# A change to a kernel

A Trainium2 kernel in raw Bass. Each change is traced through the code before it is run; then its result is given, and at the end why.

## The inputs

From the reference program:

~~~python
kernel_name = 'mk_adj_ffn_d1_adj_r2_6f88b2'
~~~

The reference program's inputs, by name, type and shape:

~~~text
x: float32 [8, 1024, 128]
adj: float32 [1024, 1024]
L0_gnn_W1: float32 [256, 128]
L0_gnn_b1: float32 [256]
L0_gnn_g1: float32 [256]
L0_gnn_be1: float32 [256]
L0_gnn_W2: float32 [128, 256]
L0_gnn_b2: float32 [128]
L0_gnn_g2: float32 [128]
L0_gnn_be2: float32 [128]
L0_ffn_Wr: float32 [128, 8]
L0_ffn_W1s: float32 [128, 512]
L0_ffn_b1s: float32 [512]
L0_ffn_W2s: float32 [512, 128]
L0_ffn_b2s: float32 [128]
L0_ffn_W1p: float32 [8, 128, 512]
L0_ffn_b1p: float32 [8, 512]
L0_ffn_W2p: float32 [8, 512, 128]
L0_ffn_b2p: float32 [8, 128]
~~~

## The kernel

This version passes the check below. Parts that the changes do not touch are left out, as marked.

~~~python
import concourse.bass as bass
from concourse import mybir
from contextlib import ExitStack
P = 128
D = 128
NODES = 1024
BATCH = 8
TOK = BATCH * NODES
CH = NODES // P
BLK = TOK // P
H = 256
HG = H // P
F = 512
FC = F // P
E = 8
T = 512
NT = TOK // T
BT = T // P
HALVES = 2
HB = BLK // HALVES
HT = NT // HALVES
TR = 256
RB = TR // P
GB = 4
YR = 4
GH = HB // GB
TILES = (2 * TOK // HALVES + E * (TR - 1)) // TR
NR = HALVES * TILES
STEP = 1
XGROUPS = ((0, 2), (2, 4), (4, 6), (6, BATCH))
LATE = 34
SUM0 = 24
ROW = D + 2
SKIP = 1 << 20
WSCALE = 256.0
EPS = 1e-5
BIG = 3.0e38
VEC = dict(b1=(0, HG), g1=(2, HG), be1=(4, HG), b2=(6, 1), g2=(7, 1), be2=(8, 1), b1s=(9, FC), b1p=(13, E * FC))
NVEC = 13 + E * FC
def build(nc, x, adj, W1, b1, g1, be1, W2, b2, g2, be2, Wr, W1s, b1s, W2s, b2s, W1p, b1p, W2p, b2p, out):
    f32, f16, i32 = mybir.dt.float32, mybir.dt.float16, mybir.dt.int32
    ALU = mybir.AluOpType
    ACT = mybir.ActivationFunctionType
    AX = mybir.AxisListType
    ds = bass.ds
    def wait_alone(engine, semaphore, value, tick):
        engine.wait_ge(semaphore, value)
        engine.sem_inc(tick, 1)
    class Experts:
        def __init__(self, engine, table):
            self.engine, self.table = engine, table
            self.regs = [engine.alloc_register(f"expert{n}") for n in range(3)]
            self.later = [engine.alloc_register(f"later{n}") for n in range(2)]
        def fetch_first(self):
            for n in range(3):
                self.engine.reg_load(self.regs[n], self.table[0:1, n:n + 1])
        def fetch(self, g):
            self.engine.load(self.later, self.table[0:1, ds(g, 2)])
        def shift(self):
            self.engine.reg_mov(self.regs[0], self.regs[2])
            for n in range(2):
                self.engine.reg_mov(self.regs[n + 1], self.later[n])
        def of(self, n):
            return self.engine.snap(self.regs[n], min_val=0, max_val=E - 1)
    ctx = ExitStack()
    with ctx:
        def sb(name, cols, dt=f32, parts=P):
            return ctx.enter_context(nc.sbuf_tensor(name, [parts, cols], dt))
        def sem(name):
            return ctx.enter_context(nc.semaphore(name))
        xres = sb("xres", BLK * D)
        region1 = sb("region1", 16384)
        region2 = sb("region2", 16384)
        misc = sb("misc", HB * ROW)
        wprep = sb("wprep", 4096)
        r1h = region1[:, :].bitcast(f16)
        at_hi, at_lo = r1h[:, 0:8192], r1h[:, 8192:16384]
        xn_hi, xn_lo = r1h[:, 16384:24576], r1h[:, 24576:32768]
        wall = r1h[:, 0:(E + 1) * 2048]
        pay0 = region1[:, 9216:9216 + HB * ROW]
        ybuf = [region1[:, 13440 + 512 * u:13952 + 512 * u] for u in range(2)]
        b2p_raw = region1[0:2, 13440:13440 + E * D]
        b2p_hi = region1[0:2, 14464:14464 + E * D // 2].bitcast(f16)
        b2p_cut = region1[0:2, 15488:15488 + E * D // 2].bitcast(f16)
        adjn = region2[:, 0:8192]
        hpre = region2
        out2 = region2[:, 0:8192]
        r2h = region2[:, 8192:16384].bitcast(f16)
        xt_hi, xt_lo = r2h[:, 0:8192], r2h[:, 8192:16384]
        h32 = region2[:, 0:FC * T]
        fh = region2[:, 2048:6144].bitcast(f16)
        h_hi = [fh[:, 4096 * u:4096 * u + 2048] for u in range(2)]
        h_lo = [fh[:, 4096 * u + 2048:4096 * u + 4096] for u in range(2)]
        xr = [region2[:, 6144 + 320 * u:6144 + 320 * u + RB * ROW] for u in range(2)]
        yr = [region2[:, 6784 + 256 * u:7040 + 256 * u] for u in range(2)]
        xrh = region2[:, 7296:7808].bitcast(f16)
        xr_hi = [xrh[:, 512 * u:512 * u + 256] for u in range(2)]
        xr_lo = [xrh[:, 512 * u + 256:512 * u + 512] for u in range(2)]
        rdest = [region2[:, 7824 + 8 * u:7824 + 8 * u + RB].bitcast(i32) for u in range(2)]
        xnf = misc[:, 0:1024]
        aggf = [misc[:, 1024 + 512 * u:1536 + 512 * u] for u in range(2)]
        mh = misc[:, 2048:3072].bitcast(f16)
        agg_hi = [mh[:, 1024 * u:1024 * u + 512] for u in range(2)]
        agg_lo = [mh[:, 1024 * u + 512:1024 * u + 1024] for u in range(2)]
        dinvrow = misc[:, 3072:4096]
        diagd = misc[:, 1024:2048]
        junk = misc[:, 0:1024]
        junkd = misc[:, 2048:2176]
        hr = [misc[:, 1024 * u:1024 * u + 1024] for u in range(2)]
        mc = misc[:, 2048:4096].bitcast(f16)
        hr_hi = [mc[:, 2048 * u:2048 * u + 1024] for u in range(2)]
        hr_lo = [mc[:, 2048 * u + 1024:2048 * u + 2048] for u in range(2)]
        pay1 = misc[:, 0:HB * ROW]
        pay = [pay0, pay1]
        yload = [[misc[:, (2 * w + k) * GB * D:(2 * w + k + 1) * GB * D] for k in range(2)] for w in range(YR)]
        wraw = [wprep[:, 1024 * u:1024 * u + 1024] for u in range(2)]
        wph = wprep[:, 2048:4096].bitcast(f16)
        wcut = [wph[:, 2048 * u:2048 * u + 2048] for u in range(2)]
        rt = [wprep[:, 256 * n:256 * n + 256] for n in range(16)]
        ident = sb("ident_sb", P)
        onesf = sb("onesf", P)
        ones16 = sb("ones16", P, f16)
        before16 = sb("before16", P, f16)
        gw1 = sb("gw1", HG * D)
        gw2 = sb("gw2", H)
        w1t_hi, w1t_lo = sb("w1t_hi", H, f16), sb("w1t_lo", H, f16)
        w2t_hi, w2t_lo = sb("w2t_hi", H, f16), sb("w2t_lo", H, f16)
        vrows = sb("vrows", P)
        vec = sb("vec", NVEC)
        wr_sb = sb("wr_sb", E)
        wr_hi, wr_lo = sb("wr_hi", E, f16), sb("wr_lo", E, f16)
        b2s_raw = sb("b2s_raw", D, parts=2)
        b2s_cut, b2s_hi = (gw1[0:2, n * D // 2:(n + 1) * D // 2].bitcast(f16) for n in range(2))
        st = sb("st", BLK * 6)
        st_bn = sb("st_bn", HG * NT * 6)
        msum, rstd = sb("msum", BLK), sb("rstd", BLK)
        mean = sb("mean", BLK)
        ids = sb("ids", BLK, i32)
        tails = sb("tails", NR * RB * 2)
        second = [sb(f"second{s}", HB * 2) for s in range(HALVES)]
        sdiff, sm2 = sb("sdiff", BLK), sb("sm2", BLK)
        mhalf = sb("mhalf", BLK)
        csum = sb("csum", CH)
        rsum, diag, dinv = sb("rsum", CH), sb("diag", CH), sb("dinv", CH)
        bnm = sb("bnm", 2 * HG)
        bna, bnc = sb("bna", 4), sb("bnc", 4)
        bnv = sb("bnv", 4)
        desc8 = sb("desc8", E)
        tile_at = sb("tile_at", TILES)
        ones_hb = sb("ones_hb", HB)
        trash = sb("trash", RB * ROW)
        idx = [sb(f"idx{k}", BLK, i32) for k in range(2)]
        tile_f = sb("tile_f", TILES)
        tile_e = sb("tile_e", NR + 1, i32)
        small = [sb(f"small{n}", E) for n in range(4)]
        small_i = sb("small_i", E, i32)
        bank = [ctx.enter_context(nc.psum_tensor(f"bank{n}", [P, 512], f32)) for n in range(8)]
        wsc = nc.dram_tensor("weights_cut", (E + 1, P, 2048), f16, kind="Internal").ap()
        xs = nc.dram_tensor("rows_by_expert", (NR * TR, ROW), f32, kind="Internal").ap()
        ys = nc.dram_tensor("rows_by_token", (2 * TOK, D), f32, kind="Internal").ap()
        small_loaded = sem("small_loaded")
        late_loaded, b2p_loaded = sem("late_loaded"), sem("b2p_loaded")
        adj_loaded = [sem(f"adj_loaded{c}") for c in range(CH)]
        x_loaded = [sem(f"x_loaded{b}") for b in range(BATCH)]
        pool_made = sem("pool_made")
        pool_pow = sem("pool_pow")
        act_tick, pool_tick = sem("act_tick"), sem("pool_tick")
        pow_in = sem("pow_in")
        dve = sem("dve")
        act_s = sem("act_s")
        w_raw = [sem(f"w_raw{u}") for u in range(2)]
        w_cut = sem("w_cut")
        w_chain = sem("w_chain")
        w_kept = [sem(f"w_kept{u}") for u in range(2)]
        wall_loaded = sem("wall_loaded")
        trash_stored = sem("trash_stored")
        prep_t = sem("prep_t")
        prep_hi = sem("prep_hi")
        prep_ready = sem("prep_ready")
        adj_eye = sem("adj_eye")
        at_t, at_hi_done, at_lo_done = sem("at_t"), sem("at_hi_done"), sem("at_lo_done")
        colsum_done = sem("colsum_done")
        rowsum_done = sem("rowsum_done")
        diagd_done = sem("diagd_done")
        dinv_in_psum = sem("dinv_in_psum")
        xn_f, xn_h, xn_l = sem("xn_f"), sem("xn_h"), sem("xn_l")
        agg_done, agg_f, agg_h, agg_l = sem("agg_done"), sem("agg_f"), sem("agg_h"), sem("agg_l")
        up1_done, up1_out = sem("up1_done"), sem("up1_out")
        bn_ready, scale_in, wr_cut = sem("bn_ready"), sem("scale_in"), sem("wr_cut")
        c_relu, c_hi, c_lo, c_lo2, c_mm, c_out = (sem(n) for n in ("c_relu", "c_hi", "c_lo", "c_lo2", "c_mm", "c_out"))
        y_done, y_t, x2_done = sem("y_done"), sem("y_t"), sem("x2_done")
        row_done, row_t, xt_h, xt_l, lg_done, lg_out = (
            sem(n) for n in ("row_done", "row_t", "xt_h", "xt_l", "lg_done", "lg_out"))
        exp_in, exp_done = sem("exp_in"), sem("exp_done")
        oh_ready, rank_done, route_ready = sem("oh_ready"), sem("rank_done"), sem("route_ready")
        dispatched = [sem(f"dispatched{s}") for s in range(HALVES)]
        stats_done, ranks_out = sem("stats_done"), sem("ranks_out")
        tails_read, hi_r, bias_cut = sem("tails_read"), sem("hi_r"), sem("bias_cut")
        second_in, y_out, dest_in = sem("second_in"), sem("y_out"), sem("dest_in")
        up_done, gelu_done, lo_done, down_done, ffn_out = (
            sem(n) for n in ("up_done", "gelu_done", "lo_done", "down_done", "ffn_out"))
        xr_loaded = [sem(f"xr_loaded{u}") for u in range(2)]
        xr_t, xr_h, xr_l = sem("xr_t"), sem("xr_h"), sem("xr_l")
        returned = [sem(f"returned{u}") for u in range(2)]
        y_loaded = [sem(f"y_loaded{w}") for w in range(YR)]
        y_used = sem("y_used")
        combined = sem("combined")
        stored = sem("stored")
        RING = 2
        block = ctx.enter_context(nc.Block())
        W1S, W1L, W2S, W2L = 0, 512, 1024, 1536
        NSH = NT * FC
        @block.sync
        def _(sp):
            def rows(v, n, at):
                sp.dma_start(vrows[at:at + n, :], v).then_inc(small_loaded, 16)
            rows(b1.rearrange("(g p) -> g p", p=P), HG, VEC["b1"][0])
            rows(g1.rearrange("(g p) -> g p", p=P), HG, VEC["g1"][0])
            rows(be1.rearrange("(g p) -> g p", p=P), HG, VEC["be1"][0])
            rows(b2.rearrange("(g p) -> g p", p=P), 1, VEC["b2"][0])
            rows(g2.rearrange("(g p) -> g p", p=P), 1, VEC["g2"][0])
            rows(be2.rearrange("(g p) -> g p", p=P), 1, VEC["be2"][0])
            rows(b1s.rearrange("(g p) -> g p", p=P), FC, VEC["b1s"][0])
            rows(b1p.rearrange("e (g p) -> (e g) p", p=P), E * FC, VEC["b1p"][0])
            sp.dma_start(gw1[:, :].rearrange("p (g d) -> p g d", g=HG),
                         W1.rearrange("(g p) d -> p g d", p=P)).then_inc(small_loaded, 16)
            sp.dma_start(gw2[:, :], W2).then_inc(small_loaded, 16)
            def raw(u, w1, w2):
                sp.dma_start(wraw[u][:, 0:F], w1).then_inc(w_raw[u], 16)
                sp.dma_start(wraw[u][:, F:2 * F].rearrange("p (c d) -> p c d", c=FC), w2).then_inc(w_raw[u], 16)
            def raw_expert(u, e):
                raw(u, W1p[ds(e, 1), :, :].rearrange("o p f -> (o p) f"),
                    W2p[ds(e, 1), :, :].rearrange("o (c p) d -> p (o c) d", p=P))
            def keep(u, e):
                sp.dma_start(wsc[ds(e, 1), :, :].rearrange("o p n -> (o p) n"), wcut[u]).then_inc(w_kept[u], 16)
# ... lines 236 to 273 left out
            def load_rows(u, g, use):
                sp.wait_ge(xr_t, use)
                sp.wait_ge(tails_read, use)
                sp.dma_start(xr[u].rearrange("p (j n) -> p j n", j=RB),
                             xs[ds(g * TR, TR), :].rearrange("(j p) n -> p j n", p=P)).then_inc(xr_loaded[u], 16)
# ... lines 279 to 290 left out
            def load_y(u, n):
                for k in range(2):
                    sp.dma_start(yload[u][k].rearrange("p (b d) -> p b d", b=GB),
                                 ys[ds(k * TOK + n * GB * P, GB * P), :].rearrange("(b p) d -> p b d", p=P)).then_inc(y_loaded[u], 16)
            def store(n):
                sp.dma_start(out[ds(n * GB * P, GB * P), :].rearrange("(b p) d -> p b d", p=P),
                             xres[:, ds(n * GB * D, GB * D)].rearrange("p (b d) -> p b d", b=GB)).then_inc(stored, 16)
            def load_pairs(first, end):
                with sp.Fori(first, end) as i:
                    for u in range(2):
                        load_rows(u, 2 * i + u, 2 * i + u - 1)
            def sum_step(w, n):
                load_y(w, n)
                load_pairs(SUM0 + 1 + n * STEP, SUM0 + 1 + (n + 1) * STEP)
            def store_earlier(n):
                sp.wait_ge(combined, n)
                store(n - 1)
            load_pairs((TILES + 1) // 2, SUM0 + 1)
            sp.wait_ge(returned[0], 16 * RB * (TILES + 1) // 2)
            sp.wait_ge(returned[1], 16 * RB * (TILES // 2))
# ... lines 311 to 314 left out
            with sp.Fori(1, GH // YR) as m:
                for w in range(YR):
                    sum_step(w, YR * m + w)
                    store_earlier(YR * m + w)
            load_pairs(SUM0 + 1 + GH * STEP, NR // 2)
            store_earlier(GH)
            sp.wait_ge(returned[0], 16 * RB * NR // 2)
# ... lines 322 to 336 left out
        def _(pool):
# ... lines 338 to 357 left out
            def inverse_root(o, v, n, turn):
                pool.wait_ge(pow_in, turn)
                pool.tensor_tensor(o, v, mhalf[:, 0:n], ALU.pow).then_inc(pool_pow, 1)
            pool.iota(ids[:, :], [[P, BLK]], base=0, channel_multiplier=1).then_inc(pool_made, 1)
            def cut(u, n, turn):
                v = wraw[u].rearrange("p (w f) -> p w f", w=2)
                parts = wcut[u].rearrange("p (w s f) -> p w s f", w=2, s=2)
                wait_alone(pool, w_raw[u], 32 * (turn + 1), pool_tick)
                pool.tensor_scalar(v, v, WSCALE, None, ALU.mult).then_inc(w_chain, 1)
                if not (isinstance(turn, int) and turn == 0):
                    pool.wait_ge(w_kept[u], 16 * turn)
                wait_alone(pool, w_chain, 2 * n + 1, pool_tick)
                pool.tensor_copy(parts[:, :, 0, :], v).then_inc(w_chain, 1)
                pool.wait_ge(w_chain, 2 * n + 2)
                pool.tensor_tensor(parts[:, :, 1, :], v, parts[:, :, 0, :], ALU.subtract).then_inc(w_cut, 1)
            def group_roots(g):
                for b in range(*XGROUPS[g]):
                    inverse_root(rstd[:, b * CH:(b + 1) * CH], sm2[:, b * CH:(b + 1) * CH], CH, 2 + g)
# ... lines 376 to 398 left out
            def dispatch(s, k, n):
                blk = s * HB + n
                pool.indirect_dma_start(xs, bass.IndirectOffsetOnAxis(idx[k][:, blk:blk + 1], 0),
                                        pay[s][:, n * ROW:(n + 1) * ROW], None).then_inc(dispatched[s], 16)
            def second_tails(s):
                pool.wait_ge(dispatched[s], 16 * HB)
                pv = pay[s].rearrange("p (b n) -> p b n", n=ROW)
                pool.tensor_copy(pv[:, :, D:ROW], second[s][:, :].rearrange("p (b n) -> p b n", n=2)).then_inc(second_in, 1)
                pool.wait_ge(second_in, s + 1)
            def give_back(u, g):
                wait_alone(pool, y_out, g + 1 + RING, pool_tick)
                wait_alone(pool, dest_in, g + 1, pool_tick)
                for j in range(RB):
                    pool.indirect_dma_start(ys, bass.IndirectOffsetOnAxis(rdest[u][:, j:j + 1], 0),
                                            yr[u][:, j * D:(j + 1) * D], None,
                                            bounds_check=2 * TOK - 1, oob_is_err=False).then_inc(returned[u], 16)
# ... lines 415 to 420 left out
            pool.wait_ge(route_ready, 2)
            for n in range(2 * HB - LATE):
                dispatch(1, 0, n)
            for g in range(LATE):
                give_back(g % 2, g)
                n = 2 * HB - LATE + g
                if n == HB:
                    second_tails(1)
                dispatch(1, n // HB, n % HB)
            with pool.Fori(LATE // 2, NR // 2) as i:
                for u in range(2):
                    give_back(u, 2 * i + u)
# ... lines 433 to 453 left out
            def xn_high(b):
                wait_alone(act, xn_f, b + 1, act_tick)
                nc.scalar.activation(xn_hi[:, ds(b * NODES, NODES)], xnf, ACT.Copy).then_inc(xn_h, 1)
            def agg_high(u, t):
                act.wait_ge(agg_f, t + 1)
                nc.scalar.activation(agg_hi[u], aggf[u], ACT.Copy).then_inc(agg_h, 1)
            def hidden_out(u, t):
                for g in range(HG):
                    wait_alone(act, up1_done, 2 * t + g + 1, act_tick)
                    nc.scalar.activation(hpre[:, ds(g * TOK + t * T, T)], bank[2 + 2 * u + g][:, :], ACT.Identity,
                                         bias=vec[:, g:g + 1], scale=1.0 / WSCALE).then_inc(up1_out, 1)
# ... lines 465 to 470 left out
            def aggregated(b, more=True):
                agg_high(1, 2 * b + 1)
                hidden_out(0, 2 * b)
                if more:
                    xn_high(b + 2)
                agg_high(0, 2 * b + 2)
                hidden_out(1, 2 * b + 1)
# ... lines 478 to 484 left out
            def relu(u, t):
                wait_alone(act, c_lo, t + 1, act_tick)
                wait_alone(act, c_lo2, t + 1, act_tick)
                for g in range(HG):
                    nc.scalar.activation(hr[u][:, g * T:(g + 1) * T], hpre[:, ds(g * TOK + t * T, T)], ACT.Relu,
                                         bias=bnc[:, g:g + 1], scale=bna[:, g:g + 1]).then_inc(c_relu, 1)
            def second_out(u, t):
                wait_alone(act, c_mm, t + 1 + RING, act_tick)
                nc.scalar.activation(out2[:, ds(t * T, T)], bank[u][:, :], ACT.Identity,
                                     bias=vec[:, 6:7], scale=1.0 / WSCALE).then_inc(c_out, 1)
# ... lines 495 to 508 left out
            def rows_high(b_, t):
                wait_alone(act, row_t, t + 1, act_tick)
                nc.scalar.activation(xt_hi[:, ds(t * T, T)], b_[:, :], ACT.Copy).then_inc(xt_h, 1)
            def exponentials(s):
                act.wait_ge(exp_in, s + 1)
                nc.scalar.activation(rt[3], rt[2], ACT.Exp).then_inc(exp_done, 1)
# ... lines 515 to 518 left out
            def gelu_shared(u, t, c):
                act.wait_ge(up_done, FC * t + c + 1)
                act.wait_ge(lo_done, FC * t + c + 1)
                nc.scalar.activation(h32[:, c * T:(c + 1) * T], bank[c][:, :], ACT.Gelu,
                                     bias=vec[:, VEC["b1s"][0] + c:VEC["b1s"][0] + c + 1], scale=1.0 / WSCALE)
                nc.scalar.activation(h_hi[u][:, c * T:(c + 1) * T], bank[c][:, :], ACT.Gelu,
                                     bias=vec[:, VEC["b1s"][0] + c:VEC["b1s"][0] + c + 1],
                                     scale=1.0 / WSCALE).then_inc(gelu_done, 1)
            def gelus_shared(u, t):
                act.wait_ge(down_done, t + 1)
                for c in range(FC):
                    gelu_shared(u, t, c)
# ... lines 531 to 540 left out
            def row_high(u, g):
                act.wait_ge(xr_t, g + 1)
                nc.scalar.activation(xr_hi[u], bank[6 + u][:, 0:TR], ACT.Copy).then_inc(xr_h, 1)
            experts = Experts(act, tile_e)
            def gelu_routed(g, number, chunks=range(FC)):
                e = experts.of(number)
                for c in chunks:
                    act.wait_ge(up_done, NSH + FC * g + c + 1)
                    wait_alone(act, lo_done, NSH + FC * g + c + 1, act_tick)
                    nc.scalar.activation(h32[:, c * TR:(c + 1) * TR], bank[c][:, 0:TR], ACT.Gelu,
                                         bias=vec[:, ds(e * FC + VEC["b1p"][0] + c, 1)],
                                         scale=1.0 / WSCALE).then_inc(gelu_done, 1)
            def weighted_out(u, g, free):
                if free is not None:
                    wait_alone(act, returned[u], free, act_tick)
                wait_alone(act, down_done, NT + g + 1 + RING, act_tick)
                for j in range(RB):
                    ins = nc.scalar.activation(yr[u][:, j * D:(j + 1) * D], bank[4 + u][:, j * D:(j + 1) * D], ACT.Copy,
                                               scale=tails[:, ds(g * RB * 2 + 2 * j + 1, 1)])
                ins.then_inc(y_out, 1)
# ... lines 561 to 590 left out
        def _(v):
            count = [0]
            def link(ins, base=None):
                count[0] += 1
                ins.then_inc(dve, 1)
                v.wait_ge(dve, count[0] if base is None else base + count[0])
# ... lines 597 to 603 left out
            def at_low(c):
                lov = at_lo.rearrange("p (m n) -> p m n", m=CH)
                hiv = at_hi.rearrange("p (m n) -> p m n", m=CH)
                for h in range(2):
                    v.wait_ge(at_hi_done, 2 * c + h + 1)
                    tt(lov[:, 4 * h:4 * h + 4, c * P:(c + 1) * P],
                       bank[2 * (c % 2) + h][:, :].rearrange("p (m n) -> p m n", m=4),
                       hiv[:, 4 * h:4 * h + 4, c * P:(c + 1) * P], ALU.subtract).then_inc(at_lo_done, 1)
            def variance(b0, n, base=None):
                sv = st[:, :].rearrange("p (b s) -> p b s", s=6)[:, b0:b0 + n, :]
                w = slice(b0, b0 + n)
                tt(msum[:, w], sv[:, :, 1], sv[:, :, 4], ALU.add)
                tt(sm2[:, w], sv[:, :, 2], sv[:, :, 5], ALU.add)
                link(tt(sdiff[:, w], sv[:, :, 1], sv[:, :, 4], ALU.subtract), base)
                ts(mean[:, w], msum[:, w], 0.5, None, ALU.mult)
                link(stt(sdiff[:, w], sdiff[:, w], D / 4.0, sdiff[:, w], ALU.mult, ALU.mult), base)
                link(tt(sm2[:, w], sm2[:, w], sdiff[:, w], ALU.add), base)
                ts(sm2[:, w], sm2[:, w], 1.0 / D, EPS, ALU.mult, ALU.add).then_inc(pow_in, 1)
            def norm_stats(b):
                v.wait_ge(x_loaded[b], 16)
                for n in range(b * CH, (b + 1) * CH):
                    ins = nc.vector.bn_stats(st[:, 6 * n:6 * n + 6], xres[:, n * D:(n + 1) * D])
                return ins
# ... lines 627 to 648 left out
            def group_stats(n):
                b0, b1 = XGROUPS[n]
                for b in range(b0, b1):
                    ins = norm_stats(b)
                link(ins)
                variance(b0 * CH, (b1 - b0) * CH)
            def normalise(b):
                v.wait_ge(pool_pow, b + 2)
                r = rstd[:, ds(b * CH, CH)]
                tt(r, r, dinv[:, :], ALU.mult).then_inc(scale_in, 1)
                v.wait_ge(scale_in, b + 1)
                for j in range(CH):
                    n = b * CH + j
                    ins = ts(xnf[:, j * D:(j + 1) * D], xres[:, ds(n * D, D)], mean[:, ds(n, 1)], rstd[:, ds(n, 1)],
                             ALU.subtract, ALU.mult)
                ins.then_inc(xn_f, 1)
            def normalised_low(b):
                v.wait_ge(xn_h, b + 1)
                tt(xn_lo[:, ds(b * NODES, NODES)], xnf, xn_hi[:, ds(b * NODES, NODES)], ALU.subtract).then_inc(xn_l, 1)
            def agg_low(u, t, wait_free):
                v.wait_ge(agg_done, t + 1)
                if wait_free:
                    v.wait_ge(up1_done, 2 * t - 2)
                tt(aggf[u], bank[u][:, :], dinvrow[:, u * T:(u + 1) * T], ALU.mult).then_inc(agg_f, 1)
                v.wait_ge(agg_h, t + 1)
                tt(agg_lo[u], aggf[u], agg_hi[u], ALU.subtract).then_inc(agg_l, 1)
            def hidden_stats(t):
                v.wait_ge(up1_out, 2 * t + 2)
                for g in range(HG):
                    ins = nc.vector.bn_stats(st_bn[:, ds((g * NT + t) * 6, 6)], hpre[:, ds(g * TOK + t * T, T)])
                return ins
# ... lines 680 to 696 left out
            def aggregated(b, more=True):
                hidden_stats(2 * b - 1)
                agg_low(1, 2 * b + 1, True)
                if more:
                    normalise(b + 2)
                hidden_stats(2 * b)
                if more:
                    normalised_low(b + 2)
                agg_low(0, 2 * b + 2, True)
# ... lines 706 to 719 left out
            def c_low(u, t):
                v.wait_ge(c_relu, 2 * t + 2)
                v.wait_ge(c_mm, t + 1)
                nc.vector.tensor_copy(hr_hi[u], hr[u]).then_inc(c_hi, 1)
                v.wait_ge(c_hi, t + 1)
                tt(hr_lo[u][:, 0:T], hr[u][:, 0:T], hr_hi[u][:, 0:T], ALU.subtract).then_inc(c_lo, 1)
            def c_stats(t):
                v.wait_ge(c_out, t + 1 + RING)
                return nc.vector.bn_stats(st_bn[:, ds(t * 6, 6)], out2[:, ds(t * T, T)])
# ... lines 729 to 742 left out
            def add_x(u, t):
                v.wait_ge(y_t, t + 1 + RING)
                tile = xres[:, ds(t * T, T)]
                tt(tile, tile, bank[u][:, :], ALU.add).then_inc(x2_done, 1)
            def x2_stats(t):
                v.wait_ge(x2_done, t + 1 + RING)
                for j in range(BT):
                    ins = nc.vector.bn_stats(st[:, ds((t * BT + j) * 6, 6)], xres[:, ds(t * T + j * D, D)])
                ins.then_inc(stats_done, 1)
# ... lines 752 to 754 left out
            def cut_bias(raw, hi, parts):
                link(ts(raw, raw, -WSCALE, None, ALU.mult))
                link(nc.vector.tensor_copy(hi, raw))
                return stt(parts, hi, ident[0:2, 1:2], raw, ALU.mult, ALU.subtract)
# ... lines 759 to 767 left out
            def rows_out(s, t, tl):
                for j in range(BT):
                    n = t * BT + j
                    ins = ts(pay[s][:, ds((tl * BT + j) * ROW, D)], xres[:, ds(n * D, D)], mean[:, ds(n, 1)], rstd[:, ds(n, 1)],
                             ALU.subtract, ALU.mult)
                ins.then_inc(row_done, 1)
            def rows_low(b_, t):
                v.wait_ge(xt_h, t + 1)
                tt(xt_lo[:, ds(t * T, T)], b_[:, :], xt_hi[:, ds(t * T, T)], ALU.subtract).then_inc(xt_l, 1)
            def logits_out(b_, t, tl):
                v.wait_ge(lg_done, t + 1 + RING)
                ts(rt[0][:, ds(tl * BT * E, BT * E)], b_[:, 0:BT * E], 1.0 / WSCALE, None, ALU.mult).then_inc(lg_out, 1)
            def eb(ap):
                return ap.rearrange("p (b o) -> p b o", o=1).broadcast_to((P, HB, E))
            def be(ap):
                return ap.rearrange("p (o e) -> p o e", o=1).broadcast_to((P, HB, E))
            def three(ap):
                return ap.rearrange("p (b e) -> p b e", e=E)
            reduce = nc.vector.tensor_reduce
            L, Z, X, EX = rt[0], rt[1], rt[2], rt[3]
# ... lines 788 to 827 left out
            def take_ranks(s):
                v.wait_ge(rank_done, s + 1)
                nc.vector.tensor_copy(rt[11].rearrange("p (e b) -> p b e", e=E), three(total))
                nc.vector.tensor_copy(rt[12], total)
                nc.vector.tensor_copy(rt[7], rank).then_inc(ranks_out, 1)
            def bases(s):
                v.wait_ge(ranks_out, s + 1)
                for e in range(E):
                    ins = nc.vector.tensor_tensor_scan(incl[:, e * HB:(e + 1) * HB], ones_hb[:, :], rt[11][:, e * HB:(e + 1) * HB],
                                                       0.0, ALU.mult, ALU.add)
                link(ins)
                sh = TR.bit_length() - 1
                link(ts(small_i[:, :], incl.rearrange("p (e b) -> p e b", e=E)[:, :, HB - 1], float(TR - 1), None, ALU.add))
                link(ts(small_i[:, :], small_i[:, :], sh, sh, ALU.logical_shift_right, ALU.logical_shift_left))
                link(nc.vector.tensor_copy(padded[:, :], small_i[:, :]))
                link(nc.vector.tensor_tensor_scan(ends[:, :], ones_hb[:, 0:E], padded[:, :], 0.0, ALU.mult, ALU.add))
                link(stt(base[:, :], ends[:, :], float(s * TILES * TR), padded[:, :], ALU.add, ALU.subtract))
# ... lines 845 to 877 left out
            def shared_low(u, t, c):
                v.wait_ge(gelu_done, FC * (t + 1) + c + 1)
                tt(h_lo[u][:, c * T:(c + 1) * T], h32[:, c * T:(c + 1) * T], h_hi[u][:, c * T:(c + 1) * T],
                   ALU.subtract).then_inc(lo_done, 1)
            def shared_out(u, t):
                tile = xres[:, ds(t * T, T)]
                v.wait_ge(down_done, t + 1 + RING)
                stt(tile, bank[4 + u][:, :], 1.0 / WSCALE, tile, ALU.mult, ALU.add).then_inc(ffn_out, 1)
            def shared_step(u, t):
                for c in range(FC):
                    shared_low(1 - u, t + 1, c)
                shared_out(u, t)
            def both_step(u, t, more):
                rows_low(bank[6], HT + t)
                if more:
                    rows_out(1, HT + t + 1, t + 1)
                for c in range(FC):
                    shared_low(1 - u, t + 1, c)
                logits_out(bank[7], HT + t, t)
                shared_out(u, t)
# ... lines 898 to 926 left out
            def keep_tails(u, g, turn):
                v.wait_ge(xr_loaded[u], 16 * turn)
                xv = xr[u].rearrange("p (j n) -> p j n", j=RB)
                nc.vector.tensor_copy(tails[:, ds(g * RB * 2, RB * 2)].rearrange("p (j n) -> p j n", j=RB),
                                      xv[:, :, D:ROW]).then_inc(tails_read, 1)
            def row_low(u, g):
                v.wait_ge(xr_h, g + 1)
                tt(xr_lo[u], bank[6 + u][:, 0:TR], xr_hi[u], ALU.subtract).then_inc(xr_l, 1)
            def routed_dest(u, g, free):
                if free is not None:
                    v.wait_ge(returned[u], free)
                v.wait_ge(tails_read, g + 1)
                tg = tails[:, ds(g * RB * 2, RB * 2)].rearrange("p (j n) -> p j n", j=RB)
                nc.vector.tensor_copy(rdest[u], tg[:, :, 0].bitcast(i32)).then_inc(dest_in, 1)
            def cut_high(u, g, n):
                w = slice(2 * n * TR, (2 * n + 2) * TR)
                if n == 0:
                    v.wait_ge(down_done, NT + g + 1)
                v.wait_ge(gelu_done, NSH + FC * (g + 1) + 2 * n + 2)
                nc.vector.tensor_copy(h_hi[u][:, w], h32[:, w]).then_inc(hi_r, 1)
            def cut_low(u, g, n):
                w = slice(2 * n * TR, (2 * n + 2) * TR)
                v.wait_ge(hi_r, 2 * g + n + 1)
                tt(h_lo[u][:, w], h32[:, w], h_hi[u][:, w], ALU.subtract).then_inc(lo_done, 2)
            def routed_cut(u, g):
                for n in range(2):
                    cut_high(u, g, n)
                    cut_low(u, g, n)
            def routed_step(u, g, free, turn):
                row_low(u, g + 2)
                cut_high(1 - u, g + 1, 0)
                keep_tails(u, g + 2, turn)
                cut_low(1 - u, g + 1, 0)
                cut_high(1 - u, g + 1, 1)
                routed_dest(u, g, free)
                cut_low(1 - u, g + 1, 1)
            def combine(u, n, turn):
                v.wait_ge(y_loaded[u], 32 * turn)
                acc = xres[:, ds(n * GB * D, GB * D)]
                tt(acc, acc, yload[u][0], ALU.add).then_inc(y_used, 1)
                v.wait_ge(y_used, n + 1)
                tt(acc, acc, yload[u][1], ALU.add).then_inc(combined, 1)
# ... lines 969 to 975 left out
            def tiles_pair(i):
                for u in range(2):
                    routed_step(u, 2 * i + u, 16 * RB * i, i + 2)
            with v.Fori(1, SUM0) as i:
                tiles_pair(i)
            with v.Fori(0, GH // YR) as m:
                for w in range(YR):
                    with v.Fori(0, STEP) as k:
                        tiles_pair(SUM0 + (YR * m + w) * STEP + k)
                    combine(w, YR * m + w, m + 1)
            with v.Fori(SUM0 + GH * STEP, NR // 2 - 1) as i:
                tiles_pair(i)
            routed_cut(1, NR - 1)
# ... lines 989 to 994 left out
        def _(pe):
# ... lines 996 to 998 left out
            def three_pass(o, l, r, start, stop, last_inc=None):
                (lh, ll), (rh, rl) = l, r
                mm(o, lh, rh, start=start, stop=False)
                mm(o, lh, rl, start=False, stop=False)
                return mm(o, ll, rh, start=False, stop=stop)
# ... lines 1004 to 1024 left out
            def aggregate(u, b, t, free):
                pe.wait_ge(xn_l, b + 1)
                if free is not None:
                    pe.wait_ge(agg_f, free)
                for m in range(CH):
                    l = (xn_hi[:, ds((b * CH + m) * D, D)], xn_lo[:, ds((b * CH + m) * D, D)])
                    w = slice(m * NODES + u * T, m * NODES + (u + 1) * T)
                    ins = three_pass(bank[u][:, :], l, (at_hi[:, w], at_lo[:, w]), m == 0, m == CH - 1)
                ins.then_inc(agg_done, 1)
            def first_product(u, t, free):
                pe.wait_ge(agg_l, t + 1)
                if free is not None:
                    pe.wait_ge(up1_out, free)
                for g in range(HG):
                    w = slice(g * P, (g + 1) * P)
                    three_pass(bank[2 + 2 * u + g][:, :], (w1t_hi[:, w], w1t_lo[:, w]), (agg_hi[u], agg_lo[u]),
                               True, True).then_inc(up1_done, 1)
# ... lines 1042 to 1080 left out
            def rows_t(s, b_, tl, free):
                t = s * HT + tl
                pe.wait_ge(row_done, t + 1)
                pe.wait_ge(xt_l, free)
                for j in range(BT):
                    ins = transpose(b_[:, j * P:(j + 1) * P], pay[s][:, (tl * BT + j) * ROW:(tl * BT + j) * ROW + D], ident[:, :])
                ins.then_inc(row_t, 1)
            def logits(b_, t, free):
                pe.wait_ge(xt_l, t + 1 + RING)
                pe.wait_ge(lg_out, free)
                for j in range(BT):
                    w = slice(t * T + j * P, t * T + (j + 1) * P)
                    ins = three_pass(b_[:, j * E:(j + 1) * E], (xt_hi[:, w], xt_lo[:, w]),
                                     (wr_hi[:, :], wr_lo[:, :]), True, True)
                ins.then_inc(lg_done, 1)
            def ranks(s):
                pe.wait_ge(oh_ready, s + 1)
                oh16 = rt[6].bitcast(f16)[:, 0:HB * E]
                mm(bank[6][:, 0:HB * E], before16[:, :], oh16, start=True, stop=True)
                mm(bank[7][:, 0:HB * E], ones16[:, :], oh16, start=True, stop=True).then_inc(rank_done, 1)
# ... lines 1101 to 1108 left out
            SW = E * 2048
            def shared_up(t):
                for c in range(FC):
                    pe.wait_ge(gelu_done, FC * t + c + 1)
                    a, b_ = SW + W1S + c * P, SW + W1L + c * P
                    three_pass(bank[c][:, :], (wall[:, a:a + P], wall[:, b_:b_ + P]),
                               (xt_hi[:, ds(t * T, T)], xt_lo[:, ds(t * T, T)]), True, True).then_inc(up_done, 1)
            def shared_down(u, t):
                pe.wait_ge(lo_done, FC * (t + 2))
                pe.wait_ge(ffn_out, t + 1)
                for j in range(BT):
                    mm(bank[4 + u][:, j * D:(j + 1) * D], ones16[0:2, :], b2s_cut, start=True, stop=False)
                    for c in range(FC):
                        l = tuple(h[:, c * T + j * P:c * T + (j + 1) * P] for h in (h_hi[u], h_lo[u]))
                        a, b_ = SW + W2S + c * D, SW + W2L + c * D
                        ins = three_pass(bank[4 + u][:, j * D:(j + 1) * D], l, (wall[:, a:a + D], wall[:, b_:b_ + D]),
                                         False, c == FC - 1)
                ins.then_inc(down_done, 1)
# ... lines 1127 to 1149 left out
            def routed_t(u, g, turn):
                pe.wait_ge(xr_loaded[u], 16 * turn)
                pe.wait_ge(xr_l, g + 1)
                for j in range(RB):
                    ins = transpose(bank[6 + u][:, j * P:(j + 1) * P], xr[u][:, j * ROW:j * ROW + D], ident[:, :])
                ins.then_inc(xr_t, 1)
            def up_part(u, g, e, c):
                l = (wall[:, ds(e * 2048 + W1S + c * P, P)], wall[:, ds(e * 2048 + W1L + c * P, P)])
                three_pass(bank[c][:, 0:TR], l, (xr_hi[u], xr_lo[u]), True, True).then_inc(up_done, 1)
            def down_part(u, e, j, c):
                if c == 0:
                    mm(bank[4 + u][:, j * D:(j + 1) * D], ones16[0:2, :], b2p_cut[:, ds(e * D, D)], start=True, stop=False)
                l = tuple(h[:, c * TR + j * P:c * TR + (j + 1) * P] for h in (h_hi[u], h_lo[u]))
                r = (wall[:, ds(e * 2048 + W2S + c * D, D)], wall[:, ds(e * 2048 + W2L + c * D, D)])
                return three_pass(bank[4 + u][:, j * D:(j + 1) * D], l, r, False, c == FC - 1)
            def routed_up(u, g, number):
                e = experts.of(number)
                pe.wait_ge(gelu_done, NSH + FC * (g + 1))
                pe.wait_ge(xr_l, g + 1 + RING)
                for c in range(FC):
                    up_part(u, g, e, c)
            def routed_down(u, g, number):
                e = experts.of(number)
                pe.wait_ge(lo_done, NSH + FC * (g + 2))
                pe.wait_ge(y_out, g + 1)
                for j in range(RB):
                    for c in range(FC):
                        ins = down_part(u, e, j, c)
                ins.then_inc(down_done, 1)
            def routed_both(u, g, number):
                e_up, e_down = experts.of(number + 1), experts.of(number)
                pe.wait_ge(gelu_done, NSH + FC * (g + 2))
                pe.wait_ge(xr_l, g + 2 + RING)
                for c in range(FC):
                    up_part(1 - u, g + 1, e_up, c)
                pe.wait_ge(lo_done, NSH + FC * (g + 2))
                for j in range(RB):
                    for c in range(FC):
                        ins = down_part(u, e_down, j, c)
                ins.then_inc(down_done, 1)
# ... lines 1190 to 1208 left out
INS = ["x", "adj"] + [f"L0_gnn_{n}" for n in ("W1", "b1", "g1", "be1", "W2", "b2", "g2", "be2")] + \
      [f"L0_ffn_{n}" for n in ("Wr", "W1s", "b1s", "W2s", "b2s", "W1p", "b1p", "W2p", "b2p")]
def kernel(**inputs):
# ... lines 1212 to 1217 left out
    for name in INS:
        a = np.ascontiguousarray(inputs[name])
        arrays[f"in_{name}"] = a
        args.append(nc.dram_tensor(f"in_{name}", a.shape, _mybir.dt.from_np(a.dtype), kind="ExternalInput").ap())
    out = nc.dram_tensor("result", (TOK, D), _mybir.dt.float32, kind="ExternalOutput").ap()
# ... lines 1223 to 1226 left out
~~~

## The check

Each version is built for the chip and then run in the instruction-level simulator with its race detector on. The run must end, and the outputs must be finite and agree with the reference within bounds. A version can fail by a data race, a semaphore race, a deadlock, NaN or inf, wrong values, a read of memory that it has not written, or a refusal by the build. The simulator fills memory that was never written with NaN and refuses most reads of bytes that still belong to an earlier tile.

## Change 1, to the kernel above

~~~diff
--- before.py
+++ after.py
@@ -28,7 +28,7 @@
 NR = HALVES * TILES
 STEP = 1
 XGROUPS = ((0, 2), (2, 4), (4, 6), (6, BATCH))
-LATE = 34
+LATE = 40
 SUM0 = 24
 ROW = D + 2
 SKIP = 1 << 20
~~~

### Trace

1. The diff has one hunk: `LATE` goes from 34 to 40. It sets `range(2 * HB - LATE)`, `range(LATE)` and `n = 2 * HB - LATE + g` in the Pool program, and the start `LATE // 2` of its `Fori`. What moves is the position of half 1's scatters into `xs` (`dispatched[1]`) relative to the `give_back` calls, which wait on `y_out` and `dest_in` and increment `returned[u]`.

2. Constants. BLK = 8192/128 = 64 and HB = 32, so 2 * HB = 64. TILES = (8192 + 8·255)//256 = 10232//256 = 39, and NR = 78. Half 0 owns tiles 0..38. Half 1 starts at row `s * TILES * TR` = 9984, which is tile 39.

3. Is every scatter and every tile still issued exactly once? Before: n = 0..29 up front, then g = 0..33 with n = 30..63, then the `Fori` from 17, g = 34. After: n = 0..23 up front, then g = 0..39 with n = 24..63, then the `Fori` from 20, g = 40. Parity holds: 40 is even, so u = g % 2 continues. Coverage is complete.

4. Does `second_tails(1)` still fall between the k = 0 and k = 1 scatters? It runs at n == 32, now g = 8 instead of g = 2. By then 32 scatters (n = 0..31) have been issued, so `dispatched[1]` can reach 16·32 = 512, the value it waits for. `second_in` then reaches 2. That place is in order.

5. What does `give_back(g)` need before Pool can move on? It waits `y_out` ≥ g + 3 and `dest_in` ≥ g + 1. `dest_in` comes from `routed_dest`, and in Vector's `routed_step(u, g, ...)` that call follows `keep_tails(u, g + 2, turn)`, whose first line is `v.wait_ge(xr_loaded[u], 16 * turn)` for tile g + 2. So give_back(g) depends on tile g + 2 having been loaded from `xs`. `row_low(u, g + 2)` ahead of it needs `xr_h`, hence the transpose of that same tile, which is the same dependency.

6. First trip, g = 0: it needs tile 2, in half 0, whose scatters precede this block. Then n = 24 is scattered. Middle trip, g = 20: it needs tile 22, still half 0, then n = 44. At g = 36 it needs tile 38, the last of half 0, then n = 60. All of these can proceed.

7. At g = 37, give_back(37) waits `dest_in` ≥ 38, which needs tile 39 in `xr[1]`. Tile 39 is the first of half 1. Its rows are scattered by token block: any of the 64 indirect DMAs can write an expert's rows, and `second_tails` shows k = 1 rows carry the second expert's data. A sound load of tile 39 therefore follows all 64 completions, `dispatched[1]` = 1024. At this point only n = 0..60 have been issued, 61 scatters, so the count stops at 976. n = 61, 62 and 63 sit behind give_back(37) in Pool's program.

8. Where is the wait for `dispatched[1]`? SP's loads of tiles below 40 are in the left-out lines, so its exact place is not printed. The printed `load_pairs` starts at pair 20, tile 40, with only `xr_t` and `tails_read` waits. The full completion increment is what shows that DMA data has landed, as the Trainium skill's page "DMA: Bandwidth & Descriptors" states, so the race-free starting version must hold this wait before tile 39. Even if it stood only before tile 40, give_back(38) would need tile 40 while n = 62 and 63 were unissued, and the cycle would be the same.

9. Does the old value avoid the cycle? With LATE = 34 the last interleaved call is give_back(33), needing tile 35, in half 0; n = 63 follows it. Interleaving stays safe only while the last g is at most 36. The new last g is 39, past that edge by three.

10. Could something release Pool another way? `y_out` for tile 37 comes from ScalarE and does not replace the `dest_in` wait. Pool's queue runs its waits in program order, so dispatches 61..63 cannot pass it. SP waits for 1024, Vector for `xr_loaded[1]`, Pool for `dest_in`: a closed ring.

11. Weighing: coverage, parity and tails are clean, and the ring at g = 37 is independent of timing. A race on `xs` would need SP's wait to be absent, which would already break the passing version. The forecast is a hang, with Pool stopped in give_back(37).

Verdict before the run: it deadlocks (chance of passing: 4 in 100).

### Result

The version deadlocked.

~~~text
DeadlockException: Deadlock detected!
simulate(): machine quiescent with 7 timeline(s) still parked — deadlock:
  Core 0: ACT waits for PE, PE waits for SP, SP waits for PL, PL waits for ACT.
  The program has branches, so an instruction said to be still to come may never run.
  Core 0: ACT is stuck at I-2387 (Activation, kernel.py:543): xr_t (Sem194) is 39 and must be >= 40. PE I-7055 (Matmult, kernel.py:1154) adds 1 on each pass of its loop, and PE is stuck in that loop at I-7216; 1 more instruction would add to it.
  Core 0: PE is stuck at I-7216 (EventSemaphore, just before kernel.py:1154): xr_loaded1 (Sem193) is 304 and must be >= 320. SP I-200 (DMACopy, kernel.py:277) would add 16, but comes 1 instruction after I-199, where SP is stuck; 10 more instructions would add to it.
  Core 0: SP is stuck at I-199 (EventSemaphore, just before kernel.py:277): dispatched1 (Sem178) is 960 and must be >= 1024. PL I-1358 (DMACopy, kernel.py:401) would add 16, but comes 7 instructions after I-1347, where PL is stuck; 3 more instructions would add to it.
  Core 0: PL is stuck at I-1347 (EventSemaphore, just before kernel.py:412): y_out (Sem185) is 38 and must be >= 39. ACT I-2355 (Activation, kernel.py:558) adds 1 on each pass of its loop, and ACT is stuck in that loop at I-2387; 4 more instructions would add to it.
  Core 0: DVE is stuck at I-4174 (TensorTensor, kernel.py:934): xr_h (Sem195) is 39 and must be >= 40. ACT I-2293 (Activation, kernel.py:543) adds 1 on each pass of its loop, and ACT is stuck in that loop at I-2387; 1 more instruction would add to it.
~~~

## Why change 1 failed

Another version passed the same check. Against the failing version:

~~~diff
--- before.py
+++ after.py
@@ -28,8 +28,8 @@
 NR = HALVES * TILES
 STEP = 1
 XGROUPS = ((0, 2), (2, 4), (4, 6), (6, BATCH))
-LATE = 40
-SUM0 = 24
+LATE = 34
+SUM0 = 22
 ROW = D + 2
 SKIP = 1 << 20
 WSCALE = 256.0
~~~

`LATE = 40` leaves too many half-1 scatters behind `give_back` calls in Pool's program. Up front 64 − 40 = 24 are issued, then one after each `give_back(g)`. Pool waits for `y_out` ≥ 39, and `give_back` waits `g + 1 + RING`, so g = 36. By then 24 + 36 = 60 scatters have been issued: `dispatched1` is 960. The last four, n = 60 to 63, sit behind that wait.

SP needs 1024 before it loads tile 39, the first tile of half 1. `xr_loaded1` is 304, which is 19 loads (the odd tiles 1 to 37), and PE needs 320 for tile 39. ACT waits in `row_high` for `xr_t` ≥ 40, again tile 39, before the `weighted_out` of tile 36. The ring is ACT, PE, SP, Pool. DVE is parked beside it in `row_low`, on `xr_h` ≥ 40.

So `give_back(g)` needs tile g + 3. `LATE = 34` ends at g = 33, which needs tile 36, inside half 0 (tiles 0 to 38). That cures the ring; `SUM0 = 22` moves the combine steps, and 24 also passed.

The rule comes from the code and the message. The same waits would never be met on a chip, so it would hang (not run); the Trainium skill's "Debugging Trainium Hangs" names unsatisfiable semaphore waits as a usual cause.

The trace in hindsight. The forecast was right, but one tile late. Step 7 decided it.

False: step 6, "At g = 36 ... All of these can proceed": Pool stops there, because it needs tile 39, not 38; by the same offset the tiles for g = 0 and g = 20 are 3 and 23. Step 8, "give_back(38) would need tile 40 while n = 62 and 63 were unissued": by that offset a wait before tile 40 would already stop `give_back(37)`, with 61 to 63 unissued. Step 7, "n = 0..60 have been issued", "976": 0..59, 960. Step 9, "needing tile 35": 36; "at most 36": 35; "past that edge by three": four. Step 10, "dispatches 61..63": 60..63; "Vector for `xr_loaded[1]`, Pool for `dest_in`": Vector waits on `xr_h`, Pool on `y_out`, and the ring runs through ACT and PE. Step 11, "give_back(37)": 36.

ACT's loop order, which sets the extra tile, is left out. Step 8 inferred SP's unprinted wait; the message confirms it before tile 39.

To carry over. When a constant moves scatters behind waits in one engine's program, find the first consumer that needs all of them and check that no interleaved wait depends on it, following every semaphore that wait uses, ACT's run-ahead included.
